# A change to a kernel

A Trainium2 kernel in Tile for eight cores. Each change is traced through the code before it is run; then its result is given, and at the end why.

## The inputs

From the reference program:

~~~python
kernel_name = 'mk_seq_postln_d1_jaxref_r2_4bfdb3'
_drawn_inputs = setup_float32
def setup_float32(seed: int=0):
    np.random.seed(seed)
    _w = jnp.asarray
    def _L0_attn_setup():
        import jax, jax.numpy as jnp
        import numpy as np
        NUM_HEADS = 16
        HIDDEN = 512
        HEAD = HIDDEN // NUM_HEADS
        key = jax.random.key(0)
        k1, k2 = jax.random.split(key)
        embeddings = jax.random.normal(k1, (4, 1024, HIDDEN), dtype=jnp.float32)
        w_qkv = jax.random.normal(k2, (HIDDEN, 3 * HIDDEN), dtype=jnp.float32) * (1.0 / np.sqrt(HIDDEN))
        return {'embeddings': embeddings, 'w_qkv': w_qkv}
    _L0_attn_in = _L0_attn_setup()
    def _L0_ffn_setup():
        import jax, jax.numpy as jnp
        import numpy as np
        BLOCK = 16
        _GRID = jnp.array([0.0, 0.5, 1.0, 1.5, 2.0, 3.0, 4.0, 6.0], dtype=jnp.float32)
        _MID = jnp.array([0.25, 0.75, 1.25, 1.75, 2.5, 3.5, 5.0], dtype=jnp.float32)
        def fp4_quant_dequant(x):
            shape = x.shape
            xb = x.reshape(shape[:-1] + (shape[-1] // BLOCK, BLOCK))
            scale = jnp.max(jnp.abs(xb), axis=-1, keepdims=True) / 6.0
            scale = jnp.maximum(scale, jnp.float32(1e-12))
            xn = xb / scale
            idx = jnp.searchsorted(_MID, jnp.abs(xn))
            q = _GRID[idx] * jnp.sign(xn) * scale
            return q.reshape(shape)
        def fp4_linear(x, w):
            xq = fp4_quant_dequant(x)
            wq = fp4_quant_dequant(w)
            return jnp.einsum('bsk,nk->bsn', xq, wq)
        key = jax.random.key(0)
        k1, k2, k3, k4 = jax.random.split(key, 4)
        H, I = (512, 1408)
        x = jax.random.normal(k1, (4, 2048, H), dtype=jnp.float32)
        w_gate = jax.random.normal(k2, (I, H), dtype=jnp.float32) * 0.02
        w_up = jax.random.normal(k3, (I, H), dtype=jnp.float32) * 0.02
        w_down = jax.random.normal(k4, (H, I), dtype=jnp.float32) * 0.02
        return {'x': x, 'w_gate': w_gate, 'w_up': w_up, 'w_down': w_down}
    _L0_ffn_in = _L0_ffn_setup()
    _d = {'L0_attn_embeddings': _L0_attn_in['embeddings'], 'L0_attn_w_qkv': _L0_attn_in['w_qkv'], 'L0_ffn_w_gate': _L0_ffn_in['w_gate'], 'L0_ffn_w_up': _L0_ffn_in['w_up'], 'L0_ffn_w_down': _L0_ffn_in['w_down']}
    _x0 = _d['L0_attn_embeddings']
    _d['L0_attn_embeddings'] = jax.random.normal(jax.random.fold_in(jax.random.key(0), 1), (8, 1024, 512), dtype=_x0.dtype)
    del _x0
    return _d
def setup_float32(seed=0):
    import zlib
    import numpy as np
    out = dict(_drawn_inputs(seed))
    spreads = {}
    factors = {}
    for name, (base, spread) in spreads.items():
        noise = np.random.default_rng([zlib.crc32(name.encode()), seed]).standard_normal(out[name].shape)
        drawn = base * np.exp(spread * noise) if base else spread * noise
        out[name] = jnp.asarray(drawn.astype(out[name].dtype))
    for name, factor in factors.items():
        out[name] = (out[name] * factor).astype(out[name].dtype)
    return out
def setup_inputs():
    return {k: jnp.asarray(v).astype(jnp.bfloat16) for k, v in setup_float32(0).items()}
~~~

## The kernel

This version passes the check below.

~~~python
import numpy as np
import concourse.tile as tile
from concourse import mybir, masks
BF = mybir.dt.bfloat16
F32 = mybir.dt.float32
I32 = mybir.dt.int32
I16 = mybir.dt.int16
ALU = mybir.AluOpType
ACTF = mybir.ActivationFunctionType
AX = mybir.AxisListType
S, H, NH, D, I = 1024, 512, 16, 32, 1408
NT, KT = S // 128, H // 128
NB_I, NB_H = I // 16, H // 16
R = 8
IS, DS = I // R, H // R
GU = KT * IS
SH = 2 * GU + 11 * DS
CH = (8, 3)
CB = (0, 8)
KSPLIT = ((0, 4, 8, 12, 16), (0, 8, 16))
MAGIC32 = 1.5 * 2.0**22
ATT_SCALE = 1.0 / np.sqrt(np.float32(H)).item()
def input_shard_spec():
    ax = ("core_a", "core_b", "hbm")
    return {
        "L0_attn_embeddings": (ax, None, None),
        "L0_ffn_w_gate": (ax, None),
        "L0_ffn_w_up": (ax, None),
        "L0_ffn_w_down": (ax, None),
    }
def kernel(tc: tile.TileContext, ins: dict, outs: list) -> None:
    nc = tc.nc
    x_d = ins["L0_attn_embeddings"]
    wqkv_d = ins["L0_attn_w_qkv"]
    wg_d, wu_d, wd_d = ins["L0_ffn_w_gate"], ins["L0_ffn_w_up"], ins["L0_ffn_w_down"]
    out_d = outs[0]
    V, A, PE, G = nc.vector, nc.scalar, nc.tensor, nc.gpsimd
    from contextlib import ExitStack
    with ExitStack() as es:
        const = es.enter_context(tc.sbuf_pool(name="const", bufs=1))
        wtmp = es.enter_context(tc.sbuf_pool(name="wtmp", bufs=1))
        ov = es.enter_context(tc.sbuf_pool(name="ov", bufs=1))
        pp = es.enter_context(tc.sbuf_pool(name="pp", bufs=8))
        work = es.enter_context(tc.sbuf_pool(name="work", bufs=2))
        stat = es.enter_context(tc.sbuf_pool(name="stat", bufs=4))
        ps_sc = es.enter_context(tc.psum_pool(name="ps_sc", bufs=2))
        ps_av = es.enter_context(tc.psum_pool(name="ps_av", bufs=1))
        ps_gu = es.enter_context(tc.psum_pool(name="ps_gu", bufs=1))
        ps_m = es.enter_context(tc.psum_pool(name="ps_m", bufs=1))
        ident = const.tile([128, 128], BF, name="ident")
        masks.make_identity(nc, ident[:])
        x_sb = const.tile([128, NT, H], BF, name="x_sb")
        wqkv = const.tile([128, KT, 3 * H], BF, name="wqkv")
        xT = const.tile([128, KT, S], BF, name="xT")
        qT = const.tile([128, 2, 4, S], BF, name="qT")
        qmask = const.tile([128, 2], F32, name="qmask")
        kT = const.tile([128, 4, S], BF, name="kT")
        v_sb = const.tile([128, NT, NH, D + 1], BF, name="v_sb")
        w_mine = const.tile([128, SH], BF, name="w_mine")
        w_gu = const.tile([128, R, 2 * GU], BF, name="w_gu")
        w_dn = const.tile([128, R, 11 * DS], BF, name="w_dn")
        w_raw = wtmp.tile([88, 4, H], BF, name="w_raw")
        wd_raw = wtmp.tile([64, I], BF, name="wd_raw")
        wq_v = wqkv_d[:, :].rearrange("(t p) c -> p t c", p=128)
        xv = x_d[0, :, :].rearrange("(t p) c -> p t c", p=128)
        def load_w(part):
            nc.sync.dma_start(out=wqkv[:, :, part * H:(part + 1) * H], in_=wq_v[:, :, part * H:(part + 1) * H])
        def load_x(t):
            nc.sync.dma_start(out=x_sb[:, t:t + 2, :], in_=xv[:, t:t + 2, :])
        load_x(0)
        load_x(2)
        load_w(1)
        load_x(4)
        load_x(6)
        load_w(0)
        load_w(2)
        nc.sync.dma_start(out=w_raw[:, 0:2, :], in_=wg_d[:, :].rearrange("(a p) c -> p a c", p=88))
        nc.sync.dma_start(out=w_raw[:, 2:4, :], in_=wu_d[:, :].rearrange("(a p) c -> p a c", p=88))
        nc.sync.dma_start(out=wd_raw[:], in_=wd_d[:, :])
        V.memset(v_sb[:, :, :, D:D + 1], 1.0)
        mhalf = const.tile([128, 1], F32, name="mhalf")
        V.memset(mhalf[:], -0.5)
        V.memset(qmask[:], 0.0)
        for w in range(2):
            for a in range(2):
                r0 = 64 * a + 32 * w
                V.memset(qmask[r0:r0 + 32, w:w + 1], 1.0)
        def bc(ap, n):
            return ap.unsqueeze(2).broadcast_to([ap.shape[0], ap.shape[1], n])
        def x_transpose(t):
            pool, tag = ((ps_m, "m"), (ps_gu, "gu0"), (ps_gu, "gu1"), (ps_av, "av"))[t % 4]
            pt = pool.tile([128, KT, 128], BF, name="xtp", tag=tag)
            for k in range(KT):
                PE.transpose(pt[:, k, :], x_sb[:, t, k * 128:(k + 1) * 128], ident[:])
            dst = xT[:, :, t * 128:(t + 1) * 128]
            if t % 2:
                A.copy(dst, pt[:])
            else:
                with tc.high_priority():
                    V.tensor_copy(dst, pt[:])
        gu_n = [0]
        open_units = {}
        def gu_tag():
            gu_n[0] += 1
            tag = "gu%d" % (gu_n[0] % 2)
            if tag in open_units:
                open_units.pop(tag)()
            return tag
        def qk_proj(part, hq, th):
            ps = ps_gu.tile([128, 512], F32, name="qkp", tag=gu_tag())
            c0 = part * H + hq * 128
            ts = slice(th * 512, (th + 1) * 512)
            for k in range(KT):
                PE.matmul(ps[:], lhsT=wqkv[:, k, c0:c0 + 128], rhs=xT[:, k, ts],
                          start=(k == 0), stop=(k == KT - 1))
            if part == 1:
                A.copy(kT[:, hq, ts], ps[:])
            else:
                A.mul(qT[:, 0, hq, ts], ps[:], qmask[:, 0:1])
                A.mul(qT[:, 1, hq, ts], ps[:], qmask[:, 1:2])
        def v_proj(t):
            ps = ps_gu.tile([128, 512], F32, name="vp", tag=gu_tag())
            for k in range(KT):
                PE.matmul(ps[:], lhsT=xT[:, k, t * 128:(t + 1) * 128], rhs=wqkv[:, k, 2 * H:3 * H],
                          start=(k == 0), stop=(k == KT - 1))
            with tc.high_priority():
                V.tensor_copy(v_sb[:, t, :, 0:D], ps[:].rearrange("p (h d) -> p h d", d=D))
        def quant_weights(raw, P, nb, half, tag, bufs):
            am = wtmp.tile([P, nb], F32, name="w_am", tag="w_am" + tag, bufs=bufs)
            sc = wtmp.tile([P, nb], F32, name="w_sc", tag="w_sc" + tag, bufs=bufs)
            inv = wtmp.tile([P, nb], F32, name="w_inv", tag="w_inv" + tag, bufs=bufs)
            off = {"d": (0, 5632), "g": (11264, 15360)}[tag]
            t = ov.tile([P, nb, 16], F32, name="w_t", tag="w_t" + tag, bufs=bufs, offset=off[0])
            a = ov.tile([P, nb, 16], F32, name="w_a", tag="w_a" + tag, bufs=bufs, offset=off[1])
            r3 = raw.rearrange("p (b k) -> p b k", k=16)
            V.tensor_reduce(out=am[:], in_=r3, op=ALU.max, axis=AX.X, apply_absolute_value=True)
            V.tensor_scalar(sc[:], am[:], 1.0 / 6.0, 1e-12, op0=ALU.mult, op1=ALU.max)
            V.reciprocal(inv[:], sc[:])
            V.tensor_scalar(inv[:], inv[:], 1.0 - 2.0**-22, None, op0=ALU.mult)
            if half:
                V.tensor_scalar(sc[:], sc[:], 0.5, None, op0=ALU.mult)
            yield
            V.tensor_tensor(out=t[:], in0=r3, in1=bc(inv[:], 16), op=ALU.mult)
            V.tensor_scalar(a[:].bitcast(I32), t[:].bitcast(I32), 0x7F800000, None, op0=ALU.bitwise_and)
            V.tensor_scalar(a[:], a[:], 1.0, MAGIC32, op0=ALU.max, op1=ALU.mult)
            V.tensor_tensor(out=t[:], in0=t[:], in1=a[:], op=ALU.add)
            G.tensor_tensor(out=t[:], in0=t[:], in1=a[:], op=ALU.subtract)
            return t, sc
        def gather(dst, src):
            with tc.collective(replica_groups=[list(range(8))], shared_outs=[dst[:]], sems=1) as cc:
                (recv,) = cc.sems
                inc = cc.remote_dma_broadcast_einops(dst[:], src, remote_sem=recv, repeat="R p f -> S p R f")
                cc.wait_inc(recv, inc, acquire=[dst[:]])
        def weights():
            pend = []
            def gu_out(m, wq):
                ps = ps_m.tile([128, KT, IS], BF, name="wtp", tag="m")
                for k in range(KT):
                    for a in range(2):
                        PE.transpose(ps[:, k, a * 88:(a + 1) * 88],
                                     wq[:, a, 4 * k:4 * (k + 1), :].rearrange("p k b -> p (k b)"), ident[0:88, 0:88])
                dst = w_mine[:, m * GU:(m + 1) * GU].rearrange("p (t f) -> p t f", t=KT)
                src = ps[:].rearrange("p t (b k) -> p t b k", k=16)
                for c in range(2):
                    n = CH[c]
                    A.copy(dst[:, :, 16 * CB[c]:16 * (CB[c] + n)].rearrange("p t (k b) -> p t b k", b=n),
                           src[:, :, CB[c]:CB[c] + n, :])
            wqs = [wtmp.tile([88, 2, 16, NB_H], BF, name="wgu_q", tag="wgu_q%d" % m) for m in range(2)]
            for j in range(4):
                m, a = j // 2, j % 2
                t, sc = yield from quant_weights(w_raw[:, j, :], 88, NB_H, False, "g", 2)
                G.tensor_tensor(out=wqs[m][:, a, :, :].rearrange("p k b -> p b k"), in0=t[:], in1=bc(sc[:], 16), op=ALU.mult)
                yield
            wq = wtmp.tile([64, I], BF, name="wd_q")
            t, sc = yield from quant_weights(wd_raw[:], 64, NB_I, True, "d", 1)
            gu_out(0, wqs[0])
            t4 = t[:].rearrange("p (r b) k -> p r b k", r=R)
            s4 = sc[:].rearrange("p (r b) -> p r b", r=R)
            yield
            gu_out(1, wqs[1])
            gather(w_gu, w_mine[:, 0:2 * GU])
            yield
            yield
            for c in range(2):
                n = CH[c]
                o = wq[:, 128 * CB[c]:128 * (CB[c] + n)].rearrange("p (k r b) -> p r b k", r=R, b=n)
                for b in range(n):
                    V.tensor_tensor(out=o[:, :, b, :], in0=t4[:, :, CB[c] + b, :],
                                    in1=bc(s4[:, :, CB[c] + b], 16), op=ALU.mult)
            yield
            yield
            ps = ps_m.tile([128, 11, DS], BF, name="wdp", tag="m")
            for j in range(11):
                PE.transpose(ps[:, j, :], wq[:, j * 128:(j + 1) * 128], ident[0:64, 0:64])
            A.copy(w_mine[:, 2 * GU:].rearrange("p (j n) -> p j n", n=DS), ps[:])
            gather(w_dn, w_mine[:, 2 * GU:])
        def scores(t, hp, half):
            hq, w = hp // 2, hp % 2
            sc = ps_sc.tile([128, 2, 512], F32, name="sc", tag="sc")
            for j in range(4):
                kt = half * 4 + j
                for a in range(2):
                    PE.matmul(sc[:, a, j * 128:(j + 1) * 128], lhsT=kT[64 * a:64 * a + 64, hq, kt * 128:(kt + 1) * 128],
                              rhs=qT[64 * a:64 * a + 64, w, hq, t * 128:(t + 1) * 128], start=True, stop=True)
            p = pp.tile([128, 2, 512], BF, name="p", tag="p")
            A.activation(p[:], sc[:], ACTF.Exp, scale=ATT_SCALE)
            return p
        def attn_av(t, hp, ps_pair, av, y):
            for a in range(2):
                h = (hp // 2) * 4 + (hp % 2) + 2 * a
                hl = h % 8
                for kt in range(NT):
                    PE.matmul(av[:, hl, :], lhsT=ps_pair[kt // 4][:, a, (kt % 4) * 128:(kt % 4 + 1) * 128],
                              rhs=v_sb[:, kt, h, :], start=(kt == 0), stop=(kt == NT - 1))
            if hp % 4 == 3:
                g = hp // 4
                rd = stat.tile([128, 8], F32, name="rd", tag="rd")
                cx = work.tile([128, 8, D], BF, name="cx", tag="cx")
                if True:
                    V.reciprocal(rd[:], av[:, :, D])
                    V.tensor_tensor(out=cx[:], in0=av[:, :, 0:D], in1=bc(rd[:], D), op=ALU.mult)
                    V.tensor_tensor(out=y[:, g * 256:(g + 1) * 256], in0=cx[:].rearrange("p h d -> p (h d)"),
                                    in1=x_sb[:, t, g * 256:(g + 1) * 256], op=ALU.add)
        bg = []
        def run_bg(budget):
            while bg and budget > 0:
                cost, fn = bg.pop(0)
                fn()
                budget -= cost
        def need(T, key):
            while key not in T:
                bg.pop(0)[1]()
        def ln_stats(T, key, y, n, fast):
            st = stat.tile([128, 6], F32, name="st", tag="st" + n)
            mv = stat.tile([128, 2], F32, name="mv", tag="mv" + n)
            r = stat.tile([128, 1], F32, name="r", tag="r" + n)
            def fin():
                V.bn_aggr(mv[:], st[:])
                G.tensor_scalar(r[:], mv[:, 1:2], 1e-5, None, op0=ALU.add)
                G.tensor_tensor(out=r[:], in0=r[:], in1=mhalf[:], op=ALU.pow)
                if not fast:
                    G.tensor_scalar(mv[:, 0:1], mv[:, 0:1], -1.0, None, op0=ALU.mult)
                T[key] = (mv, r, fast)
            return [(0.7, lambda: V.bn_stats(st[:], y())), (0.2, fin)]
        def ln_apply(y, outp, mv, r, fast):
            if fast:
                V.tensor_scalar(outp, y, mv[:, 0:1], r[:], op0=ALU.subtract, op1=ALU.mult)
            else:
                G.tensor_scalar(outp, y, mv[:, 0:1], r[:], op0=ALU.add, op1=ALU.mult)
        def quant(T, key, src, nb, mul, tag, fast):
            m1 = work.tile([128, nb], F32, name="m1", tag="m1" + tag)
            sf = work.tile([128, nb], F32, name="sf", tag="sf" + tag)
            ivb = work.tile([128, nb], BF, name="ivb", tag="ivb" + tag)
            scb = work.tile([128, nb], BF, name="scb", tag="scb" + tag)
            t = work.tile([128, 16, nb], BF, name="qt", tag="qt" + tag)
            e = work.tile([128, 16, nb], BF, name="qe", tag="qe" + tag)
            q = work.tile([128, 16, nb], BF, name="qq", tag="qq" + tag)
            kb = lambda ap: ap.unsqueeze(1).broadcast_to([128, 16, nb])
            eng = V if fast else G
            us = nb * 16 / 960.0
            def scales():
                V.tensor_scalar(sf[:], m1[:], 1.0 / 6.0, 1e-12 * mul, op0=ALU.mult, op1=ALU.max)
                with nc.allow_low_precision(reason="scale rounded to bf16 as the data it multiplies"):
                    V.reciprocal(ivb[:], sf[:])
                G.tensor_copy(scb[:], sf[:])
            def last():
                V.tensor_tensor(out=t[:], in0=t[:], in1=e[:], op=ALU.add)
                eng.tensor_tensor(out=t[:], in0=t[:], in1=e[:], op=ALU.subtract)
                eng.tensor_tensor(out=q[:], in0=t[:], in1=kb(scb[:]), op=ALU.mult)
                T[key] = q[:].rearrange("p k b -> p (k b)")
            h = nb if nb <= 32 else nb // 2
            res = [(h * 16 / 960.0, lambda b0=b0: V.tensor_reduce(out=m1[:, b0:b0 + h],
                    in_=src()[:, :, b0:b0 + h].rearrange("p k b -> p b k"), op=ALU.max, axis=AX.X,
                    apply_absolute_value=True)) for b0 in range(0, nb, h)]
            return res + [
                (0.25 + nb / 110.0, scales),
                (us * (1.0 if tag == "x" else 0.5) + 0.1, lambda: V.tensor_tensor(out=t[:], in0=src(), in1=kb(ivb[:]), op=ALU.mult)),
                (us * 0.25 + 0.1, lambda: V.tensor_scalar(e[:].bitcast(I16), t[:].bitcast(I16), 0x7F80, None, op0=ALU.bitwise_and)),
                (us * 0.25 + 0.1, lambda: V.tensor_scalar(e[:], e[:], 1.0, 96.0, op0=ALU.max, op1=ALU.mult)),
                (us * 0.5 + 0.1, last)]
        def ffn(t, y):
            last = t == NT - 1
            T = {}
            ev = []
            def at(step):
                return lambda fn: ev.append((step, len(ev), fn))
            def fast():
                return last or t >= 6 or state["drain"]
            def push(items):
                bg.extend(items)
                if fast():
                    run_bg(1e9)
            @at(1)
            def _():
                push(ln_stats(T, "ln1", lambda: y[:], "a", fast()))
            @at(3)
            def _():
                need(T, "ln1")
                T["x1"] = work.tile([128, H], BF, name="x1", tag="x1", bufs=3)
                ln_apply(y[:], T["x1"][:], *T["ln1"])
            @at(5)
            def _():
                push(quant(T, "xq", lambda: T["x1"][:].rearrange("p (b k) -> p k b", k=16), NB_H, 1.0, "x", fast()))
            u0 = U0[t]
            @at(u0 - 2)
            def _():
                need(T, "xq")
                pt = ps_gu.tile([128, KT, 128], BF, name="xqp", tag=gu_tag())
                T["xqT"] = work.tile([128, KT, 128], BF, name="xqT", tag="xqT")
                for k in range(KT):
                    PE.transpose(pt[:, k, :], T["xq"][:, k * 128:(k + 1) * 128], ident[:])
                V.tensor_copy(T["xqT"][:], pt[:])
                T["hT"] = work.tile([128, 11, 128], BF, name="hT", tag="hT")
                T["h"] = [work.tile([128, 16, R * n], BF, name="h", tag="h%d" % n) for n in CH]
            def tanh_gate(u):
                c, k0, k1, ps, N = u
                th = work.tile([128, 256], F32, name="th", tag="th")
                sg = work.tile([128, 256], BF, name="sg", tag="sg")
                up = work.tile([128, 256], BF, name="up", tag="up")
                A.activation(th[:, 0:N], ps[:, 0, 0:N], ACTF.Tanh, scale=0.5)
                A.copy(up[:, 0:N], ps[:, 1, 0:N])
                return th, sg, up
            def gate_up(u, th, sg, up):
                c, k0, k1, ps, N = u
                with tc.high_priority():
                    V.scalar_tensor_tensor(out=sg[:, 0:N], in0=th[:, 0:N], scalar=1.0, in1=ps[:, 0, 0:N], op0=ALU.add, op1=ALU.mult)
                (V if fast() else G).tensor_tensor(out=T["h"][c][:, k0:k1, :].rearrange("p k b -> p (k b)"), in0=sg[:, 0:N],
                                                   in1=up[:, 0:N], op=ALU.mult)
            def closer(tag, u, *tiles):
                done = []
                def close():
                    if not done:
                        done.append(1)
                        if open_units.get(tag) is close:
                            del open_units[tag]
                        gate_up(u, *tiles)
                open_units[tag] = close
                return close
            def unit(i, c, k0, k1):
                n = CH[c]
                N = (k1 - k0) * R * n
                def mm(m):
                    for k in range(KT):
                        off = m * GU + k * IS + 16 * CB[c] + k0 * n
                        PE.matmul(T["ps"][:, m, 0:N].rearrange("p (k r b) -> p k r b", k=k1 - k0, r=R), lhsT=T["xqT"][:, k, :],
                                  rhs=w_gu[:, :, off:off + (k1 - k0) * n].rearrange("p r (k b) -> p k r b", b=n),
                                  start=(k == 0), stop=(k == KT - 1))
                def gate():
                    T["tag"] = gu_tag()
                    T["ps"] = ps_gu.tile([128, 2, 256], F32, name="gu", tag=T["tag"])
                    mm(0)
                def up():
                    mm(1)
                    u = (c, k0, k1, T["ps"], N)
                    T["fin%d" % i] = closer(T["tag"], u, *tanh_gate(u))
                if last or t >= 6:
                    at(u0 + 2 * i)(lambda: (gate(), up()))
                else:
                    at(u0 + 2 * i)(gate)
                    at(u0 + 2 * i + 1)(up)
                at(u0 + 2 * i + 2)(lambda: T["fin%d" % i]())
            units = [(c, k0, k1) for c in range(2) for k0, k1 in zip(KSPLIT[c], KSPLIT[c][1:])]
            def quant_h(c, d):
                at(u0 + d)(lambda: push(quant(T, "hq%d" % c, lambda: T["h"][c][:], R * CH[c], 2.0, "h%d" % c, fast())))
            def transpose_h(c, d):
                @at(u0 + d)
                def _():
                    need(T, "hq%d" % c)
                    n = CH[c]
                    pt2 = ps_gu.tile([128, 8, 128], BF, name="hp", tag=gu_tag())
                    for j in range(n):
                        PE.transpose(pt2[:, j, :], T["hq%d" % c][:, j * 128:(j + 1) * 128], ident[:])
                    A.copy(T["hT"][:, CB[c]:CB[c] + n, :], pt2[:, 0:n, :])
            for i, u in enumerate(units):
                unit(i, *u)
            quant_h(0, 9)
            quant_h(1, 13)
            transpose_h(0, 17)
            transpose_h(1, 19)
            tp = u0 + (28 if t < 5 else 21)
            def down(j0, j1):
                if j0 == 0:
                    T["pd"] = ps_m.tile([128, R, DS], F32, name="pd", tag="m")
                for j in range(j0, j1):
                    PE.matmul(T["pd"][:], lhsT=T["hT"][:, j, :], rhs=w_dn[:, :, j * DS:(j + 1) * DS],
                              start=(j == 0), stop=(j == 10))
            for i, (j0, j1) in enumerate(((0, 3), (3, 6), (6, 9), (9, 11))):
                at(tp + i)(lambda j0=j0, j1=j1: down(j0, j1))
            @at(tp + 4)
            def _():
                T["z"] = work.tile([128, H], BF, name="z", tag="z")
                push([(0.6, lambda: V.tensor_tensor(out=T["z"][:], in0=T["pd"][:].rearrange("p r n -> p (r n)"),
                                                    in1=T["x1"][:], op=ALU.add))]
                     + ln_stats(T, "ln2", lambda: T["z"][:], "b", fast()))
            @at(tp + 7)
            def _():
                need(T, "ln2")
                o = work.tile([128, H], BF, name="o", tag="o")
                ln_apply(T["z"][:], o[:], *T["ln2"])
                every = ov.tile([128, R, H], BF, name="every", tag="every", bufs=2, offset=0)
                gather(every, o[:])
                nc.sync.dma_start(out=out_d[:, t * 128:(t + 1) * 128, :].rearrange("r p c -> p r c"), in_=every[:])
            ev.sort(key=lambda x: x[:2])
            now = 0
            while ev:
                if state["drain"]:
                    now = max(now, ev[0][0])
                while ev and ev[0][0] <= now:
                    ev.pop(0)[2]()
                yield
                now += 1
        U0 = (18, 17, 16, 14, 12, 10, 8, 8)
        E = mybir.EngineType
        es.enter_context(tc.manual_schedule(engines={E.PE, E.Activation, E.DVE}))
        for t in range(4):
            x_transpose(t)
        qk_proj(1, 0, 0)
        for t in range(4, 8):
            x_transpose(t)
        qk_proj(0, 0, 0)
        qk_proj(1, 0, 1)
        gens = [weights()]
        state = {"drain": False}
        pending = []
        jobs = []
        for qd in range(1, 4):
            jobs += [(qk_proj, 1, qd, 0), (qk_proj, 1, qd, 1), (qk_proj, 0, qd, 0)]
        vj = [(v_proj, t) for t in range(NT)]
        jobs = jobs[0:3] + vj[0:5] + vj[5:8] + jobs[3:6] + jobs[6:9] + [(qk_proj, 0, qd, 1) for qd in range(4)]
        def flush(lag):
            while len(pending) > lag:
                t, hp, pair = pending.pop(0)
                if hp == 0:
                    state["y"] = work.tile([128, H], BF, name="y", tag="y")
                if hp % 4 == 0:
                    state["av"] = ps_av.tile([128, 8, D + 1], F32, name="av", tag="av")
                attn_av(t, hp, pair, state["av"], state["y"])
                if hp == 7:
                    gens.append(ffn(t, state["y"]))
        def filler(s, ab):
            def job():
                if jobs:
                    j = jobs.pop(0)
                    j[0](*j[1:])
            job()
            if ab:
                flush(3 if s < 6 else 2 if s == 6 else 1)
            for g in list(gens):
                if next(g, "end") == "end":
                    gens.remove(g)
            job()
            run_bg(0.8)
        for s in range(8 * NT):
            t, hp = s // 8, s % 8
            pair = []
            for half in range(2):
                pair.append(scores(t, hp, half))
                filler(s, half) if half == 0 else None
            pending.append((t, hp, pair))
            filler(s, 1)
        flush(0)
        state["drain"] = True
        while gens:
            for g in gens[::-1]:
                if next(g, "end") == "end":
                    gens.remove(g)
~~~

## The check

Each version is built for the chip and then run in the instruction-level simulator with its race detector on. The run must end, and the outputs must be finite and agree with the reference within bounds. A version can fail by a data race, a semaphore race, a deadlock, NaN or inf, wrong values, a read of memory that it has not written, or a refusal by the build. The simulator fills memory that was never written with NaN and refuses most reads of bytes that still belong to an earlier tile. Tile gives a tile its slot at its first write; tiles of one tag take their slots in the order in which the code first writes them, while other ready work may be reordered; a deadlock over slots is found when the kernel is built.

## Change 1, to the kernel above

~~~diff
--- before.py
+++ after.py
@@ -409,7 +409,7 @@
                     ev.pop(0)[2]()
                 yield
                 now += 1
-        U0 = (18, 17, 16, 14, 12, 10, 8, 8)
+        U0 = (18, 17, 17, 17, 17, 16, 12, 8)
         E = mybir.EngineType
         es.enter_context(tc.manual_schedule(engines={E.PE, E.Activation, E.DVE}))
         for t in range(4):
~~~

### Trace

1. The diff has one hunk: `U0 = (18, 17, 16, 14, 12, 10, 8, 8)` becomes `(18, 17, 17, 17, 17, 16, 12, 8)`. It moves the FFN step numbers of tokens tiles 2 to 6. This shifts the first writes and last reads of `xqT`, `h8`/`h3`, `hT`, `x1`, `z`, PSUM tags `gu0`/`gu1` and `m`. No shape, operand or space total changes.

2. Clock. Each s calls `filler(s, 0)` and `filler(s, 1)`, so fillers are numbered F = 0..127. The pair (t, hp 7) is popped by `flush(1)` at s = 8t+8, ab = 1. Thus `ffn(t)` runs now = 0 at F = 16t+17, for t = 0..6. `ffn(7)` is appended by `flush(0)` and lives only in the drain.

3. New u0 in F: t0 35, t1 50, t2 66, t3 82, t4 98, t5 113, t6 125. With `tp = u0 + (28 if t < 5 else 21)`, tp is at F = 63, 78, 94, 110, 126; t5 would be 134. Before the change t4 had tp at F = 121 and its `z` at 125, inside the fillers.

4. `work` tags with two slots. `hT` is written from u0+17 and read through tp+3, which is u0+31 for t < 5. The tile two later starts its copy 31 steps later for t1/t3 (83 against t0's last read at 66; 130 against t3's at 113). `xqT` and `h` live about 20 steps or less. These rotations close on the numbers.

5. Does `need` empty `bg`? `xq` is pushed at step 5 and needed at u0-2, at least 6. `hq0` is pushed at u0+9 and needed at u0+17, `hq1` at 13 and 19. Every key is queued before it is needed.

6. `x1` has `bufs=3`. Its first write is `ln_apply(y[:], T["x1"][:], *T["ln1"])` at step 3, and its last read is `in1=T["x1"][:]` in the `z` add, pushed at tp+4. x1(t+3) reuses the slot of x1(t). For t = 2: `z` is pushed at F = 98; t5's `ln1` is pushed also at F = 98, but `list(gens)` serves t2 first. The queue is FIFO, so `need(T, "ln1")` pops z(2) before x1(5) is written. The middle trip closes.

7. For t = 3: `z` is pushed at F = 114. t6's step 1 is at F = 114, later in `gens`, and its fast `push` runs the whole queue, so z(3) precedes x1(6) at F = 116. This closes too.

8. For t = 4: now at F = 127 is 127-81 = 46, and tp = 45. Only `down(0, 3)` and `down(3, 6)` have been issued. Steps 47, 48 and 49 (the `z` push) remain for the drain.

9. The drain walks `gens[::-1]`, so order 7, 6, 5, 4, one step group per round. Round 1: ffn7 takes step 1 and runs all of `bg` (z(4) is not in it); ffn4 takes 47, `down(6, 9)`. Round 2: ffn7 jumps to step 3 and writes x1(7); ffn4 then takes 48. Round 3: ffn4 takes 49 and issues z(4).

10. Which slot may x1(7) take? Slots hold x1(4), x1(5), x1(6). ffn5 stands at step 35 in round 2 with its `z` at 41, and ffn6 is still in its units, so none is released. The rotation gives x1(4)'s slot, released only after z(4).

11. On which engine? `fast()` is true at ffn7's step 1 and travels in `T[key] = (mv, r, fast)`, so x1(7) is written by `V.tensor_scalar(outp, y, ...)`. z(4) is `V.tensor_tensor`. Both are DVE, and `tc.manual_schedule(engines={E.PE, E.Activation, E.DVE})` names DVE, which reads as code order on that engine. The Trainium skill also states that VectorE's queue is strict FIFO. The write of x1(7) stands ahead of z(4) on that queue and waits for z(4) to release its slot: a cycle.

12. In the old schedule z(4) was pushed at F = 125 and was emitted at latest by ffn7's round 1 `push`, one round before x1(7), so no cycle existed there.

13. Remaining place: pd(5) on tag `m` is first written in round 3 (step 37), ahead of z(4) in code. PE would wait there, but pd(4)'s matmuls end in round 2, so this alone is no cycle.

14. The finding of steps 9 to 11 is certain if DVE keeps code order. No wrong value or race precedes it, since slot waits are found at build. The forecast is a slot deadlock on `x1`, reported when the kernel is built; the only doubt is whether z(4) could be hoisted on DVE.

Verdict before the run: it deadlocks (chance of passing: 9 in 100).

### Result

The version deadlocked.

~~~text
concourse.bass_interp.DeadlockException: Deadlock detected!
Tile x1_4342 (needed by I-4343, InstTensorScalarPtr from kernel.py::247) is waiting for a slot of tag 'x1' (without tag= or offset=, a tile's tag is its name) of pool 'work' (bufs=3); all of that tag's slots are held by x1_2814, x1_3344, x1_3882.
Tile gu_4346 (needed by I-4347, InstMatmult from kernel.py::345) is waiting for a slot of tag 'gu0' of pool 'ps_gu' (bufs=1); all of that tag's slots are held by gu_4315.
If the tiles on a line above must be live at the same time, raise bufs= for their tag or give some of them another tag.
Core 0, ins I-4344, InstTensorScalarPtr from kernel.py::326 deadlocked waiting for instruction I-4343, InstTensorScalarPtr from kernel.py::247 to start in instruction I-4344
Core 0, ins I-4345, InstTensorTensor from kernel.py::327 deadlocked waiting for instruction I-4344, InstTensorScalarPtr from kernel.py::326 to complete in instruction I-4345
Core 0, ins I-4348, InstMatmult from kernel.py::345 deadlocked waiting for instruction I-4347, InstMatmult from kernel.py::345 to start in instruction I-4348
Core 0, ins I-4349, InstMatmult from kernel.py::345 deadlocked waiting for instruction I-4348, InstMatmult from kernel.py::345 to start in instruction I-4349
Core 0, ins I-4353, InstMatmult from kernel.py::345 deadlocked waiting for instruction I-4352, I
~~~

## Trying a fix

Steps 9 to 11 found it: I-4343 at line 247 is ln_apply for x1(7), tile x1_4342; x1_2814, x1_3344 and x1_3882 are x1(4) to x1(6). I-4344 and gu_4346 queue behind it. A fourth slot lets x1(7) reuse x1(3)'s, already released.

~~~diff
--- before.py
+++ after.py
@@ -297,5 +297,5 @@
             def _():
                 need(T, "ln1")
-                T["x1"] = work.tile([128, H], BF, name="x1", tag="x1", bufs=3)
+                T["x1"] = work.tile([128, H], BF, name="x1", tag="x1", bufs=4)
                 ln_apply(y[:], T["x1"][:], *T["ln1"])
             @at(5)
~~~

With four slots x1(7) waits only for z(3), issued before x1(6). The extra slot costs 1024 bytes per partition; the tiles then total about 207072 of roughly 212992 usable. In drain round 3 pd(5) precedes z(4) in code, but PE waits there while DVE reaches z(4), so it closes. Later turns of hT, h, z and m also close. The remaining doubt is an uncounted allocation or a hidden fault in the drain. Chance of passing: 90 in 100.

The patched version passed the check.

The patched version passed, so four `x1` slots, with no other edit, remove the cycle in the drain. The run confirms no byte total and was not repeated on a chip. The patch cures the fault for the check: x1(7) no longer depends on z(4), and `U0` stays whole. It gives up 1024 bytes per partition. Changing the drain's visiting order `gens[::-1]` to oldest first would not be enough by itself: ffn7 would still write x1(7) in round 2, and ffn4 would still issue z(4) in round 3. No run tested that order.

## Why change 1 failed

The rule comes from the code and the message: a slot's last reader, or anything that this reader waits for, must not stand behind the write that needs that slot on an in-order engine. Here the reader z(4) itself stands behind the write of x1(7) on DVE.

What protected these lines before the change was the old u0 = 12 for tile 4. It put z(4) at filler 125, emitted no later than the first `push` of ffn7 and so before x1(7), and three slots were enough.

On a chip. The build stops while the instructions are being ordered, so no program exists and nothing reaches a chip.

The trace in hindsight. The forecast before the first run was right, by the right cause. Steps 8 to 11 decided it, and they hold. Step 4 has one slip: "31 steps later for t1/t3". By step 3's list t1 and t3 lie at 50 and 82, which is 32; the 31 belongs to t0/t2 and t3/t5, and its closing still holds. Step 1 says too much of `x1`: its first write stays at step 3 whatever `U0` holds, and only its last read, in the `z` add, moves. Step 11 inferred code order from `manual_schedule` ("reads as code order"); the message's wait of one DVE instruction for the one before it "to start" settles that, and with it step 14's doubt that z(4) might be hoisted. Step 13 judged the wait on tag `m` harmless; the patched version leaves that order as it was and passed.

To carry over. When a change delays stages of a software pipeline under a manual engine order, find for each rotating tag which emission comes first in the drain: the write that reuses a slot or the last read that frees it. Do this with the drain's own visiting order, here reversed and one step group per round. Where the write comes first, it is a deadlock only if the last read, or what that read waits for, is held behind the write; pd(5) on tag `m` is emitted before z(4) and is harmless, because z(4) is on another engine and needs nothing that PE issues after pd(5).
